# A change to a kernel

A Trainium2 kernel in raw Bass. Each change is traced through the code before it is run; then its result is given, and at the end why.

## The inputs

The reference program's inputs, by name, type and shape:

~~~text
L0_attn_x: float32 [8, 512, 128]
L0_attn_Wq: float32 [128, 128]
L0_attn_Wk: float32 [128, 128]
L0_attn_Wv: float32 [128, 128]
L0_attn_Wo: float32 [128, 128]
L0_attn_bo: float32 [128]
L0_ffn_Wr: float32 [128, 32]
L0_ffn_br: float32 [32]
L0_ffn_Wg_s: float32 [128, 64]
L0_ffn_bg_s: float32 [64]
L0_ffn_Wu_s: float32 [128, 64]
L0_ffn_bu_s: float32 [64]
L0_ffn_Wd_s: float32 [64, 128]
L0_ffn_bd_s: float32 [128]
L0_ffn_Wg: float32 [32, 128, 64]
L0_ffn_bg: float32 [32, 64]
L0_ffn_Wu: float32 [32, 128, 64]
L0_ffn_bu: float32 [32, 64]
L0_ffn_Wd: float32 [32, 64, 128]
L0_ffn_bd: float32 [32, 128]
L1_attn_w_qkv: float32 [128, 384]
L1_attn_w_out: float32 [128, 128]
L1_attn_b_out: float32 [128]
L1_attn_gamma: float32 [128]
L1_attn_beta: float32 [128]
L1_ffn_W1: float32 [8, 128, 512]
L1_ffn_b1: float32 [8, 512]
L1_ffn_W2: float32 [8, 512, 128]
L1_ffn_b2: float32 [8, 128]
L1_ffn_Wr: float32 [128, 8]
L1_ffn_br: float32 [8]
~~~

## The kernel

This version passes the check below. Parts that the changes do not touch are left out, as marked.

~~~python
# ... lines 1 to 4 stand in the diff
ALU = mybir.AluOpType
ACT = mybir.ActivationFunctionType
AX_X = mybir.AxisListType.X
F32 = mybir.dt.float32
F32R = mybir.dt.float32r
BF16 = mybir.dt.bfloat16
U32 = mybir.dt.uint32
P = 128
D = 128
NB, S = 8, 512
NT = S // P
H, HD = 16, 8
E0, K0, I0 = 32, 8, 64
NP = E0 // 2
NPS = NP + 1
E1, I1 = 8, 512
HC = I1 // P
NJ = E1 * HC
# ... lines 23 to 25 left out
NPART = 3
GQ = D // HD
# ... lines 28 to 30 left out
WR1, UP1, DOWN1 = 0, 1, 1 + NJ
NW1 = 2 * NJ + 1
WO = 3
BG, BU, BDS, BR0, B1, B2, BR1 = 0, NPS, 2 * NPS, 2 * NPS + 1, 2 * NPS + 2, 2 * NPS + 2 + NJ, 2 * NPS + 2 + NJ + E1
NBIAS = BR1 + 1
C_ID, C_NEG, C_NEGT, C_SEL0, C_SEL1 = 0, P, 2 * P, 3 * P, 3 * P + NP * P
NCONST = C_SEL1 + E1 * P
C_OSEL = NCONST
NCONST_ALL = C_OSEL + 4 * (HD + 1)
STAGES = ("ffn0", "attn0", "ffn0", "ffn1", "attn1", "ffn1")
FIRST1 = 3
LAG = 3
NH0, NH1 = 5, 4
NHID = 3
# ... lines 45 to 47 left out
QUAD = 4
# ... lines 49 to 51 left out
ROUND = 16
DOWNS = ("down0", "down1", "down2")
TAIL = {
# ... lines 55 to 62 stand in the diff
                        (7, "act", "aT_hi"), (7, "dve", "aT_lo"), (8, "pe", "proj"), (9, "dve", "res")),
    ("attn1", "attn1"): ((0, "pe", "pv_last"), (1, "dve", "half"), (2, "dve", "fin"), (3, "act", "aT_hi"),
                         (4, "dve", "aT_lo"), (6, "pe", "proj"), (7, "dve", "y_norm"), (8, "pool", "y_rstd"), (9, "dve", "y_scale"), (10, "pool", "y_add")),
    ("ffn1", "attn1"): ((0, "pe", "pv_last"), (0, "dve", "half"), (0, "dve", "fin"), (3, "act", "aT_hi"),
# ... lines 67 to 71 left out
PREP = {
    "ffn0": ((6, 7, 9, 10, 10, 10), (11, 11, 12, 12, 13, 14, 15, 16, 16)),
    "attn0": ((0, 0, 1, 3, 3, 3), (5, 5, 6, 6, 7, 8, 9, 11, 11)),
    "ffn1": ((9, 10, 12, 14, 14, 15), (17, 17, 19, 19, 20, 24, 25, 29, 29)),
    "attn1": ((0, 1, 2, 3, 3, 3), (8, 8, 9, 9, 10, 11, 12, 13, 13)),
}
QKV_AT = {
    "ffn0": (None, 11, 11, 11, 12, 12, 12, 13, 14),
    "attn0": (None, 5, 5, 5, 7, 7, 7, 9, 9),
    "ffn1": (14, 17, 17, 18, 19, 19, 20, 21, 21),
    "attn1": (11, 4, 4, 4, 5, 5, 5, 7, 7),
}
FIRST_PUT = {"ffn0": 16, "ffn1": 25}
W1_AT = (10, 12, 14, 16)
PC = 32
NROW = 3
# ... lines 88 to 92 left out
NPAIR = 3
HEAD_ORDER = (0, 2, 1, 3)
ACT_THIRD = (0, 2, 4, 6, 8, 10)
HALF_AT = {"attn0": 13, "attn1": 9}
# ... lines 97 to 100 left out
class Steps:
    def __init__(self, sem, per):
        self.sem, self.per = sem, per
    def begin(self, visit):
        self.base, self.k = visit * self.per, 0
    def mark(self, ins):
        ins.then_inc(self.sem, 1)
# ... lines 108 to 132 left out
def build(nc, x_in, w0, w1, wa, biases, bd3, rows, consts, out, scratch, mixed):
    nc.disable_value_cache = True
    ctx = ExitStack()
    with ctx:
        def sb(name, shape, dt, stack=ctx):
            return stack.enter_context(nc.sbuf_tensor(name, shape, dt))
        def sem(name):
            return ctx.enter_context(nc.semaphore(name))
        x = sb("x", [P, NB * NT, D], F32)
        wa_hi, wa_lo = sb("wa_hi", [P, 2, 4, P], F32R), sb("wa_lo", [P, 2, 4, P], F32R)
        bias = sb("bias", [P, NBIAS], F32)
# ... lines 144 to 157 left out
        yT = sb("yT", [P, S], F32)
        lgT = sb("lgT", [E0, S], F32)
        aff, sel, wgt = (sb(n, [P, NT, E0], F32) for n in ("aff", "sel", "wgt"))
        m8 = sb("m8", [P, NT, 8], F32)
        i8 = sb("i8", [P, NT, 8], U32)
        i8f = sel[:, :, E1:2 * E1]
        iota8 = sb("iota8", [P, NT, 8], F32)
        den = sb("den", [P, 2, NT], F32)
        wparts = sb("wparts", [P, NT, NPART * E0], BF16)
        with ExitStack() as part:
            mem1 = AttnMemory("attn1", lambda name, shape, dt: sb(name, shape, dt, part))
        w0_hi, w0_lo = sb("w0_hi", [P, NW0, P], F32R), sb("w0_lo", [P, NW0, P], F32R)
        aT_mix = mixed_sb
        with ExitStack() as part:
            mem0 = AttnMemory("attn0", lambda name, shape, dt: sb(name, shape, dt, part))
        w1_hi, w1_lo = sb("w1_hi", [P, NW1, P], F32R), sb("w1_lo", [P, NW1, P], F32R)
        with ExitStack() as part:
            stage_w = sb("stage_w", [P, 4, LOAD], F32, part)
            stage_c = sb("stage_c", [P, NCONST_ALL], F32, part)
            stage_bd = sb("stage_bd", [96, 2, D], F32, part)
        with ExitStack() as part:
            gate = sb("gate", [P, 2, S], F32, part)
            prod = sb("prod", [P, 2, S], F32, part)
            hid = sb("hid", [P, NHID, S], F32, part)
# ... lines 182 to 187 stand in the diff
            probs = sb("probs", [P, PRING, QUAD, S], F32, part)
        pair = [ctx.enter_context(nc.psum_tensor(f"pair{i}", [P, 2, S], F32)) for i in range(NPAIR)]
        bank6, bank7 = (ctx.enter_context(nc.psum_tensor(f"bank{i}", [P, S], F32)) for i in (6, 7))
        bank = [pair[i // 2][:, i % 2, :] for i in range(2 * NPAIR)] + [bank6, bank7]
# ... lines 192 to 198 left out
        const_ready, pool_init = sem("const_ready"), sem("pool_init")
# ... lines 200 to 207 left out
        silu_ready, prod_ready, hid_ready = sem("silu_ready"), sem("prod_ready"), sem("hid_ready")
        hi_ready, lo_ready, h_used = sem("hi_ready"), sem("lo_ready"), sem("h_used")
        y_ps, yT_ready, y_tok = sem("y_ps"), sem("yT_ready"), sem("y_tok")
# ... lines 211 to 216 stand in the diff
        scr_w, st_in = sem("scratch_written"), [sem(f"stack_in{g}") for g in range(NQ)]
        init0, init1 = Steps(sem("init0_steps"), 4), Steps(sem("init1_steps"), 3)
        s_ready, s_half, st_half = sem("s_ready"), sem("s_half"), sem("st_half")
# ... lines 220 to 222 left out
        s1_ps, p1_ready, pv1_done = sem("s1_ps"), [sem(f"p1_ready{j}") for j in range(QUAD)], sem("pv1_done")
# ... lines 224 to 238 left out
        w1_hif, w1_lof = (w.rearrange("p a b -> p (a b)") for w in (w1_hi, w1_lo))
        passed = {}
        class Chunk:
            def __init__(self, s, c):
                self.s, self.c, self.kind = s, c, STAGES[s]
                fixed = isinstance(c, int)
                self.first, self.last = fixed and c == 0, fixed and c == NB - 1
                self.very_first = self.first and s == 0
                self.causal = self.kind == "attn0"
                self.layer = 0 if self.causal else 1
                self.mem = {"attn0": mem0, "attn1": mem1}.get(self.kind)
# ... lines 250 to 269 left out
            def half(self):
# ... lines 271 to 279 left out
        def settle(eng):
            if eng.engine not in passed:
                passed[eng.engine] = sem(f"passed{len(passed)}")
            eng.sem_inc(passed[eng.engine], 1)
        def products(eng, o, w_hi_, w_lo_, v_hi, v_lo, start=True, stop=True, **kw):
# ... lines 285 to 287 left out
        def reader(i, ring, n):
            if i >= ring:
                return i - ring + 1
            return max(r for r in range(n) if r % ring == i) + 1 - n
# ... lines 292 to 301 left out
        def run(eng, who, prep, tail_, main, between=None):
# ... lines 303 to 347 left out
        def pe_prep(eng, step, ch):
            w_hi_, w_lo_, blk, ne = (w0_hi, w0_lo, WR0, E0) if ch.kind == "ffn0" else (w1_hi, w1_lo, WR1, E1)
            if step == "turn":
# ... lines 351 to 358 left out
                for t in range(NT):
                    ins = eng.transpose(bank7[:, t * P:(t + 1) * P], xn[:, t, :], ident[:, :])
                ins.then_inc(xnT_ps, 1)
            if step == "logits":
# ... lines 363 to 365 left out
                products(eng, bank7[:, :], w_hi_[:, blk, :], w_lo_[:, blk, :],
                         xnT_hi[:, ch.half, :], xnT_lo[:, ch.half, :]).then_inc(lgT_ps, 1)
            if step == "lg":
                eng.wait_ge(lgT_ready, ch.gf + 1)
                settle(eng)
                for t in range(NT):
                    ins = eng.transpose(bank7[:, t * ne:(t + 1) * ne], lgT[0:ne, t * P:(t + 1) * P], ident[0:ne, 0:ne])
                ins.then_inc(lg_ps, 1)
            if step == "wT":
                st = top0 if ch.kind == "ffn0" else top1
                eng.wait_ge(st.sem, ch.g * st.per + st.per)
                for t in range(NT):
                    ins = eng.transpose(bank7h[0:NPART * ne, t * P:(t + 1) * P], wparts[:, t, 0:NPART * ne], identb)
                ins.then_inc(wT_ps, 1)
# ... lines 380 to 383 left out
            if step in ("q", "k"):
                i = "qk".index(step)
                products(eng, bank7[:, :], wa_hi[:, ch.layer, i, :], wa_lo[:, ch.layer, i, :],
                         xnT_hi[:, ch.half, :], xnT_lo[:, ch.half, :]).then_inc(proj_ps, 1)
            if step == "v":
                for t in range(NT):
                    ts = slice(t * P, (t + 1) * P)
                    ins = products(eng, bank7[:, ts], xnT_hi[:, ch.half, ts], xnT_lo[:, ch.half, ts],
                                   wa_hi[:, ch.layer, 2, :], wa_lo[:, ch.layer, 2, :])
                ins.then_inc(proj_ps, 1)
        def down0(eng, ch, p):
            eng.wait_ge(hi_ready, ch.g * NPS + p + 1)
            eng.wait_ge(lo_ready, ROUND + ch.g * NPS + p + 1)
            if p == 0 and ch.g_positive:
                eng.wait_ge(yT_ready, ch.g)
            products(eng, bank[5][:, :], w0_hi[:, DOWN0 + p, :], w0_lo[:, DOWN0 + p, :],
                     h_hi[:, p % NH0, :], h_lo[:, p % NH0, :], start=(p == 0), stop=False).then_inc(h_used, 1)
            if p == NPS - 1:
                for j in range(NPART):
                    ins = eng.matmul(bank[5][:, :], bd_parts[:, j, :], wT[:, ch.parity, :], start=False, stop=(j == NPART - 1))
                ins.then_inc(y_ps, 1)
        def down1(eng, ch, j):
            e = j // HC
            if j % 2 == 0:
                eng.wait_ge(lo1p_ready, ROUND + ch.g * (NJ // 2) + j // 2 + 1)
            else:
                eng.wait_ge(lo1v_ready, ROUND + ch.g * (NJ // 2) + j // 2 + 1)
            if j % HC == 0:
                eng.wait_ge(ze_ready, ROUND + ch.g * E1 + reader(e, 2, E1))
                if j == 0 and ch.s == FIRST1 and ch.first:
                    eng.wait_ge(yT_ready, ch.gf)
            ybank = bank[5 if e % 2 == 0 else 3]
            products(eng, ybank[:, :], w1_hi[:, DOWN1 + j, :], w1_lo[:, DOWN1 + j, :], h_hi[:, j % NH1, :], h_lo[:, j % NH1, :],
                     start=(j % HC == 0), stop=(j % HC == HC - 1)).then_inc(h1_used, 1)
        def pv0(eng, ch, quad, part):
            if part == 0:
                eng.wait_ge(v_put, NQ * ch.ga + quad + 1)
            if part == 0 and quad % 2 == 0 and not ch.first:
                eng.wait_ge(o_turned, 2 * ch.ga + quad // 2)
            elif part == 0 and quad == 2:
                eng.wait_ge(o_turned, 2 * ch.ga + 1)
            eng.wait_ge(p0_masked, ch.g * NS0 + quad * NF + (2, 4, 5)[part])
            for kb in ((0,), (1, 3), (2,))[part]:
                q0 = kb * P
                for j in range(QUAD):
                    fill = (j // 2, 2 + j // 2, 4)[part]
                    at = (0, P if kb == 1 else 0, 256 * (j // 2))[part]
                    ins = eng.matmul(bank6[PC * j:PC * (j + 1), q0:S], mem0.v_st[:, kb, quad, j, :],
                                     probs0[:, fill, j % 2, at:at + S - q0], start=(quad % 2 == 0 and kb == 0),
                                     stop=(quad % 2 == 1 and kb == 2), skip_group_check=True)
            ins.then_inc(pv0_done, 1)
        def pv1(eng, ch, n):
# ... lines 436 to 440 left out
            for j in range(QUAD):
                eng.wait_ge(p1_ready[j], ROUND + i + 1)
                ins = eng.matmul(bank[5 + quad // 2][PC * j:PC * (j + 1), :], mem1.v_st[:, kb, quad, j, :],
                                 probs[:, n % PRING, j, :], start=(n % 8 == 0), stop=(n % 8 == 7))
            ins.then_inc(pv1_done, 1)
        def pe_tail(eng, step, ch):
            mem = ch.mem
            if step in DOWNS:
                if ch.kind == "ffn0":
                    down0(eng, ch, NPS - LAG + DOWNS.index(step))
                else:
                    down1(eng, ch, NJ - LAG + DOWNS.index(step))
            if step == "y_tok":
# ... lines 454 to 461 stand in the diff
            if step == "pv_last":
                pv1(eng, ch, NS1 - 1)
            if step in ("pv_13", "pv_2"):
                pv0(eng, ch, NQ - 1, 1 if step == "pv_13" else 2)
            if step == "proj":
                eng.wait_ge(aT_lo_ready, ch.ga + 1)
                if ch.kind == "attn1" and not ch.last:
                    eng.wait_ge(x_done, ONE + ch.G)
                elif ch.last or ch.causal and isinstance(ch.c, int) and ch.c == NB - 2:
# ... lines 471 to 473 left out
                for t in range(NT):
                    ts = slice(t * P, (t + 1) * P)
                    ins = products(eng, tail_bank(ch)[:, ts], mem.aT_hi[:, ts], mem.aT_lo[:, ts],
                                   wa_hi[:, ch.layer, WO, :], wa_lo[:, ch.layer, WO, :])
                ins.then_inc(o_ps, 1)
        def pe_ffn0(eng, ch, p):
            base = ROUND + ch.g * NPS
            eng.wait_ge(silu_ready, base + reader(p, 2, NPS))
            xh, xl = xnT_hi[:, ch.half, :], xnT_lo[:, ch.half, :]
            products(eng, bank[p % 2][:, :], w0_hi[:, GATE0 + p, :], w0_lo[:, GATE0 + p, :], xh, xl).then_inc(g_ready, 1)
            if p:
                weight(eng, ch, p - 1)
            eng.wait_ge(prod_ready, ROUND + ch.g * NPS + reader(p, 2, NPS))
            products(eng, bank[2 + p % 2][:, :], w0_hi[:, UP0 + p, :], w0_lo[:, UP0 + p, :],
                     xnT_hi[:, ch.half, :], xnT_lo[:, ch.half, :]).then_inc(u_ready, 1)
            if p >= LAG:
                down0(eng, ch, p - LAG)
        def weight(eng, ch, p):
            if p == 0:
                eng.wait_ge(wT_ready, ch.gf + 1)
            eng.wait_ge(hid_ready, ROUND + ch.g * NPS + (p if p else -1))
            eng.matmul(bank[4][:, :], cbf[0:NPART * E0, C_SEL0 + p * P:C_SEL0 + (p + 1) * P], wT[:, ch.parity, :],
                       start=True, stop=True).then_inc(wb_ready, 1)
# ... lines 497 to 506 stand in the diff
                e = j // HC
                if e == 0:
                    eng.wait_ge(wT_ready, ch.gf + 1)
                eng.wait_ge(rb_ready, ROUND + ch.g * E1 + e)
                eng.matmul(bank[4][:, :], cbf[0:NPART * E1, C_SEL1 + e * P:C_SEL1 + (e + 1) * P],
                           wT[0:NPART * E1, ch.parity, :], start=True, stop=True).then_inc(rb_ps, 1)
            if j >= LAG:
                down1(eng, ch, j - LAG)
# ... lines 515 to 517 left out
        def scores_by_query(eng, ch, f, b, heads):
# ... lines 519 to 525 left out
            for j in heads:
                rows_ = slice(PC * j, PC * j + NROW * HD)
                for i, (qt, at) in enumerate(Q_FILLS[fill][1]):
# ... lines 529 to 531 left out
            for j in heads:
                at, n = ((384, 1), (384, 1), (256, 2), (256, 2), (at0 + 128, 1))[fill]
                ins = eng.matmul(pair[b][:, j % 2, at:at + n * P], identb, neg if n == 1 else neg.unsqueeze(1).broadcast_to([P, 2, P]),
                                 start=False, stop=True, skip_group_check=True)
            ins.then_inc(s_half if first_half else s_ready, 1)
        def scores_by_key(eng, ch, f, b, heads):
# ... lines 538 to 544 left out
            for j in heads:
                rows_ = slice(PC * j, PC * j + NROW * HD + 2)
                for i, (kb, at) in enumerate(K_FILLS[fill][1]):
                    w, at = S - kb * P, at + at0
                    ins = eng.matmul(pair[b][:, j % 2, at:at + w], mem0.k_st[rows_, quad, kb * P:(kb + 1) * P],
                                     mem0.q_st[rows_, quad, kb * P:S], start=(i == 0), stop=True, skip_group_check=True)
            ins.then_inc(st_half if first_half else st_ready, 1)
        def pe_attn0(eng, ch, n):
            quad, fill = n // NF, n % NF
            if n == 0 and ch.first:
                eng.wait_ge(silu_ready, ROUND + ch.gf * NPS)
                eng.wait_ge(prod_ready, ROUND + ch.gf * NPS)
                eng.wait_ge(hid_ready, ROUND + ch.gf * NPS)
# ... lines 558 to 582 left out
        def pe_attn1(eng, ch, n):
# ... lines 584 to 586 left out
            if n == 0 and ch.first:
                eng.wait_ge(ze_ready, ROUND + ch.stages_before("ffn1") * NB * E1)
            for j in HEAD_ORDER:
                rows_ = slice(PC * j, PC * j + NROW * HD)
                eng.wait_ge(p1_ready[j], ROUND + i)
# ... lines 592 to 595 left out
        def act_prep(eng, step, ch):
            ne, br = (E0, BR0) if ch.kind == "ffn0" else (E1, BR1)
            if step == "hi":
                eng.wait_ge(xnT_ps, ONE + ch.G + 1)
                eng.activation(xnT_hi[:, ch.half, :], bank7[:, :], ACT.Copy).then_inc(xnT_hi_ready, 1)
            if step == "lgT":
                eng.wait_ge(lgT_ps, ch.gf + 1)
                eng.activation(lgT[0:ne, :], bank7[0:ne, :], ACT.Identity, bias=bias[0:ne, br:br + 1]).then_inc(lgT_ready, 1)
            if step == "aff":
                eng.wait_ge(lg_ps, ch.gf + 1)
                src = bank7[:, 0:NT * ne].rearrange("p (t e) -> p t e", e=ne)
                eng.activation(aff[:, :, 0:ne], src, ACT.Sigmoid if ch.kind == "ffn0" else ACT.Copy).then_inc(aff_ready, 1)
            if step == "exp" and ch.kind == "ffn1":
                eng.wait_ge(mx_ready, ch.g + 1)
                eng.activation(wgt[:, :, 0:E1], sel[:, :, 0:E1], ACT.Exp).then_inc(e_ready, 1)
            if step == "wT_out":
                eng.wait_ge(wT_ps, ch.gf + 1)
                eng.activation(wT[0:NPART * ne, ch.parity, :], bank7h[0:NPART * ne, 0:S], ACT.Copy).then_inc(wT_ready, 1)
            if step in ("q_hi", "k_hi"):
                i = "qk".index(step[0])
                eng.wait_ge(proj_ps, 3 * ch.ga + i + 1)
                eng.activation(ch.mem.parts[:, i, 0, :], bank7[:, :], ACT.Copy, scale=SCALE if i == 0 else 1.0).then_inc(hi_cut, 1)
            if step == "v_out":
                eng.wait_ge(proj_ps, 3 * ch.ga + 3)
                eng.wait_ge(v_put, NQ * ch.ga)
                eng.activation(ch.mem.v_tok[:, :, :, :, :].rearrange("p t q h d -> p (t q h d)"), bank7[:, :], ACT.Copy).then_inc(v_ready, 1)
        def act_tail(eng, step, ch):
            mem = ch.mem
            if step == "y_out":
                eng.wait_ge(y_ps, ch.g + 1)
                eng.activation(yT[:, :], bank[5][:, :], ACT.Identity, bias=bias[:, BDS:BDS + 1]).then_inc(yT_ready, 1)
            if step == "aT_hi":
# ... lines 628 to 631 left out
                eng.activation(mem.aT_hi[:, :], (mixed_sb if ch.causal else mem.aT)[:, :], ACT.Copy).then_inc(aT_hi_ready, 1)
        def act_ffn0(eng, ch, p):
            def hi_part(q):
                eng.wait_ge(hid_ready, ROUND + ch.g * NPS + q + 1)
                eng.wait_ge(h_used, ROUND + ch.g * NPS + reader(q, NH0, NPS))
                eng.activation(h_hi[:, q % NH0, :], hid[:, q % NHID, :], ACT.Copy).then_inc(hi_ready, 1)
            eng.wait_ge(g_ready, ch.g * NPS + p + 1)
            eng.wait_ge(prod_ready, ROUND + ch.g * NPS + reader(p, 2, NPS))
            eng.activation(gate[:, p % 2, :], bank[p % 2][:, :], ACT.Silu, bias=bias[:, BG + p:BG + p + 1]).then_inc(silu_ready, 1)
            if p >= 1:
                hi_part(p - 1)
            if ch.s == FIRST1 - 1 and p in W1_AT:
                i = W1_AT.index(p)
                eng.wait_ge(w1_in, 16 * (NW1_LOADS * ch.c + i + 1))
                eng.activation(w1_hif[:, bass.ds((NW1_LOADS * ch.c + i) * LOAD1, LOAD1)], stage_w1[:, :], ACT.Copy).then_inc(w1_hi_done, 1)
            if p == NPS - 1:
                hi_part(p)
        def act_ffn1(eng, ch, j):
            if j == 0 and ch.s == FIRST1 and ch.first:
                eng.wait_ge(lo_ready, ROUND + ch.gf * NPS)
                eng.wait_ge(h_used, ROUND + ch.gf * NPS - LAG)
            if j % HC == 2:
                e = j // HC
# ... lines 655 to 673 stand in the diff
                eng.wait_ge(x_done, ONE + ch.s * NB)
            if quad or not ch.first:
                eng.wait_ge(pv0_done, 3 * (NQ * ch.g + quad - 1) + 1 + fill // 2)
            eng.wait_ge(st_ready, ch.g * NS0 + n + 1)
            eng.activation(probs0[:, fill, :, :], pair[(2 * n + 1) % NPAIR][:, :, :], ACT.Exp).then_inc(p0_full, 1)
        def act_attn1(eng, ch, n):
            i = ch.g * NS1 + n
            if n == 0 and ch.first:
                eng.wait_ge(x_done, ONE + ch.s * NB)
            eng.wait_ge(pv1_done, ROUND + i - PRING + 1)
            for j in HEAD_ORDER:
                if j in act_heads(n):
                    eng.wait_ge(s1_ps, i * QUAD + HEAD_ORDER.index(j) + 1)
                    eng.activation(probs[:, n % PRING, j, :], bank[j][:, :], ACT.Relu).then_inc(p1_ready[j], 1)
        def dve_prep(eng, step, ch):
            if step == "ln":
# ... lines 690 to 696 left out
                settle(eng)
# ... lines 698 to 700 left out
                st.mark(eng.tensor_scalar(ve[:, :], mv[:, :, 1], LN_EPS, None, ALU.add))
            if step == "xn":
# ... lines 703 to 706 left out
                if before is not None and before.kind == "attn1":
# ... lines 708 to 712 left out
            if step == "lo":
                eng.wait_ge(xnT_hi_ready, ch.G + 1)
                eng.tensor_tensor(xnT_lo[:, ch.half, :], bank7[:, :], xnT_hi[:, ch.half, :].bitcast(F32),
                                  ALU.subtract).then_inc(xnT_lo_ready, 1)
# ... lines 717 to 726 left out
            if step == "q_lo":
                eng.wait_ge(hi_cut, 2 * ch.ga + 1)
                eng.scalar_tensor_tensor(ch.mem.parts[:, 0, 1, :], bank7[:, :], SCALE, ch.mem.parts[:, 0, 0, :].bitcast(F32),
                                         ALU.mult, ALU.subtract).then_inc(lo_cut, 1)
            if step == "k_lo":
                eng.wait_ge(hi_cut, 2 * ch.ga + 2)
                eng.tensor_tensor(ch.mem.parts[:, 1, 1, :], bank7[:, :], ch.mem.parts[:, 1, 0, :].bitcast(F32),
                                  ALU.subtract).then_inc(lo_cut, 1)
# ... lines 735 to 770 left out
        def top1_a(eng, ch):
# ... lines 772 to 776 left out
            for t in range(NT):
                v = st.mark(eng.max(m8[:, t, :], aff[:, t, 0:E1]))
            eng.wait_ge(st.sem, v)
            settle(eng)
            for t in range(NT):
                v = st.mark(eng.max_index(i8[:, t, :], m8[:, t, :], aff[:, t, 0:E1]))
# ... lines 783 to 788 left out
            v = st.mark(eng.tensor_tensor(r, r, bc(m8[:, :, 0:1]), ALU.mult))
            v = st.mark(eng.tensor_tensor(w, w, bc(m8[:, :, 1:2]), ALU.mult))
            eng.wait_ge(st.sem, v)
            v = st.mark(eng.tensor_tensor(r, r, w, ALU.add))
# ... lines 793 to 795 left out
            eng.tensor_tensor(r, r, bc(den[:, 0, :].unsqueeze(2)), ALU.subtract).then_inc(mx_ready, 1)
        def top1_b(eng, ch):
            st = top1
            w = wgt[:, :, 0:E1]
            eng.wait_ge(e_ready, ch.g + 1)
            v = st.mark(eng.tensor_reduce(den[:, 0, :], w, AX_X, ALU.add))
# ... lines 802 to 804 left out
            v = st.mark(eng.tensor_tensor(w, w, over_experts(den[:, 1, :].unsqueeze(2)), ALU.mult))
            eng.wait_ge(st.sem, v)
            weight_parts(eng, st, E1)
            st.end()
        def combine(eng, ch, e):
# ... lines 810 to 828 stand in the diff
                cols = bass.ds((NW1_LOADS * ch.c + i) * LOAD1, LOAD1)
                eng.wait_ge(w1_hi_done, NW1_LOADS * ch.c + i + 1)
                eng.tensor_tensor(w1_lof[:, cols], stage_w1[:, :], w1_hif[:, cols].bitcast(F32), ALU.subtract).then_inc(w1_lo_done, 1)
            eng.wait_ge(silu_ready, ROUND + ch.g * NPS + p + 1)
            eng.wait_ge(u_ready, ch.g * NPS + p + 1)
            eng.wait_ge(hid_ready, ROUND + ch.g * NPS + reader(p, 2, NPS))
            settle(eng)
            eng.scalar_tensor_tensor(prod[:, p % 2, :], bank[2 + p % 2][:, :], bias[:, BU + p:BU + p + 1],
                                     gate[:, p % 2, :], ALU.add, ALU.mult).then_inc(prod_ready, 1)
            eng.wait_ge(prod_ready, ROUND + ch.g * NPS + p + 1)
            eng.wait_ge(lo_ready, ROUND + ch.g * NPS + reader(p, NHID, NPS))
            if p < NP:
                eng.wait_ge(wb_ready, ch.g * NP + p + 1)
# ... lines 842 to 857 stand in the diff
        def take_half(eng, ch, half):
            mem, n = ch.mem, 2 * ch.ga + half
            if ch.causal:
                eng.wait_ge(pv0_done, 3 * (NQ * ch.g + 2 * half + 2))
                src = bank6
            else:
                eng.wait_ge(pv1_done, ROUND + ch.g * NS1 + (2 * half + 2) * NT)
                src = bank[5 + half]
# ... lines 866 to 871 left out
            else:
                eng.tensor_scalar(rden[:, 0, :, :], o[:, :, :, HD], KERN_EPS, None, ALU.add).then_inc(eps_added, 1)
                eng.wait_ge(eps_added, 2 * ch.g + half + 1)
                eng.reciprocal(rden[:, 1, :, :], rden[:, 0, :, :]).then_inc(rden_ready, 1)
            eng.wait_ge(rden_ready, n + 1)
            if half == 0:
                eng.wait_ge(aT_ready, ch.ga)
            eng.tensor_tensor(
                mem.attn[:, :, 16 * half:16 * half + 16].rearrange("p n (g d) -> p n g d", d=HD), o[:, :, :, 0:HD],
                rden[:, 1, :, :].unsqueeze(3).broadcast_to([P, NBLK, 2, HD]), ALU.mult).then_inc(attn_ready, 1)
        def finish(eng, ch):
            mem = ch.mem
            eng.wait_ge(attn_ready, 2 * ch.ga + 2)
            if ch.causal:
                eng.wait_ge(perm_out, 64 * ch.g)
                dst = mem.aT[:, :].rearrange("p (q n b) -> p n b q", q=GQ, b=2)
            else:
                eng.wait_ge(aT_lo_ready, ch.ga)
                dst = mem.aT[:, :]
            eng.transpose(dst, mem.attn[:, :, :].rearrange("p n c -> p (n c)")).then_inc(aT_ready, 1)
# ... lines 892 to 931 left out
        def dve_attn1(eng, ch, n):
# ... lines 933 to 936 left out
            for j in HEAD_ORDER:
                if j not in act_heads(n):
                    eng.wait_ge(s1_ps, i * QUAD + HEAD_ORDER.index(j) + 1)
                    eng.tensor_scalar(probs[:, n % PRING, j, :], bank[j][:, :], 0.0, None, ALU.max).then_inc(p1_ready[j], 1)
        def dve_tail(eng, step, ch):
            if step == "combine":
                combine(eng, ch, E1 - 1)
            if step == "x_up":
                eng.wait_ge(y_tok, ch.gf + 1)
                settle(eng)
                eng.scalar_tensor_tensor(xs_of(ch), bank6[:, :].rearrange("p (t d) -> p t d", d=D), 0.5, xs_of(ch),
                                         ALU.mult, ALU.add).then_inc(x_done, 1)
# ... lines 949 to 952 left out
            if step == "aT_lo":
                eng.wait_ge(aT_hi_ready, ch.ga + 1)
                eng.tensor_tensor(ch.mem.aT_lo[:, :], (mixed_sb if ch.causal else ch.mem.aT)[:, :],
                                  ch.mem.aT_hi[:, :].bitcast(F32), ALU.subtract).then_inc(aT_lo_ready, 1)
            ob = tail_bank(ch)[:, :].rearrange("p (t d) -> p t d", d=D)
            if step == "res" and ch.causal:
                eng.wait_ge(o_ps, ch.ga + 1)
                eng.wait_ge(x_biased, ch.ga + 1)
                eng.tensor_tensor(xs_of(ch), ob, xs_of(ch), ALU.add).then_inc(x_done, 1)
            if step == "y_norm":
# ... lines 963 to 967 left out
                v = st.mark(eng.tensor_tensor(xk, ob, xk, ALU.add))
# ... lines 969 to 972 left out
                settle(eng)
# ... lines 974 to 976 left out
                eng.tensor_scalar(y_ve[:, :], y_mv[:, :, 1], LN_EPS, None, ALU.add).then_inc(y_var, 1)
            if step == "y_scale":
                xk = mem1.xk[:, ch.parity, :, :]
                eng.wait_ge(y_rstd_ready, ch.g + 1)
                for t in range(NT):
                    v = tail.mark(eng.tensor_scalar(xk[:, t, :], xk[:, t, :], y_mv[:, t, 0:1], y_rstd[:, t:t + 1],
                                                    ALU.subtract, ALU.mult))
                tail.end()
        def pool_prep(eng, step, ch):
# ... lines 986 to 988 left out
            if step == "keep":
                eng.wait_ge(ln_steps.sem, ch.G * 13 + 13)
                if not ch.first:
                    eng.wait_ge(x_done, ONE + ch.G - 1)
                eng.tensor_tensor(mem1.xk[:, ch.parity, :, :], xn[:, :, :], row_of(1), ALU.add).then_inc(kept, 1)
            if step == "put":
# ... lines 995 to 1000 stand in the diff
            if step == "y_add":
                eng.wait_ge(tail.sem, 13 * ch.g + 13)
                xk = mem1.xk[:, ch.parity, :, :]
                eng.tensor_tensor(xk, xk, row_of(2), ALU.mult).then_inc(y_scaled, 1)
                eng.wait_ge(y_scaled, ch.g + 1)
                eng.wait_ge(x_biased, ch.ga + 1)
                eng.tensor_tensor(xs_of(ch), xs_of(ch), xk, ALU.add).then_inc(x_done, 1)
        def put_values(eng, ch, quad):
# ... lines 1009 to 1012 left out
            if quad == 0 and ch.first:
                init = init0 if ch.causal else init1
                eng.wait_ge(init.sem, init.per)
            if not ch.first and ch.causal:
                eng.wait_ge(pv0_done, 3 * (NQ * (ch.g - 1) + quad + 1))
            elif not ch.first:
                eng.wait_ge(pv1_done, ROUND + (ch.g - 1) * NS1 + (quad + 1) * NT)
            settle(eng)
            at = VC * (quad % 2)
            eng.tensor_copy(ch.mem.v_st[:, :, quad, :, at:at + HD], ch.mem.v_tok[:, :, quad, :, :]).then_inc(v_put, 1)
        def pool_attn(eng, ch, slot):
            if slot == BIAS_AT:
                eng.wait_ge(ln_steps.sem, ch.G * 13 + 13)
                eng.tensor_tensor(xs_of(ch), xs_of(ch), row_of(0 if ch.causal else 3), ALU.add).then_inc(x_biased, 1)
# ... lines 1027 to 1029 left out
            if slot == put_at[-1] and not ch.first:
# ... lines 1031 to 1033 left out
        def mask(eng, ch, n):
            fill = n % NF
            eng.wait_ge(p0_full, ch.g * NS0 + n + 1)
            settle(eng)
# ... lines 1038 to 1043 left out
        def pool_main(eng, ch, slot):
            if ch.kind == "ffn0":
                p = slot
                eng.wait_ge(hi_ready, ch.g * NPS + p + 1)
                eng.tensor_tensor(h_lo[:, p % NH0, :], hid[:, p % NHID, :], h_hi[:, p % NH0, :].bitcast(F32),
                                  ALU.subtract).then_inc(lo_ready, 1)
            elif ch.kind == "ffn1":
# ... lines 1051 to 1058 stand in the diff
            eng.wait_ge(st_in[NQ - 1], 32 * ch.ga)
            for i in range(2):
                for part in range(2):
# ... lines 1062 to 1066 left out
        def read_stacks(eng, ch, g):
            if g == 0:
                eng.wait_ge(scr_w, 32 + (ch.ga + 1) * 2 * NROW * 16)
            if not ch.first and ch.causal:
                eng.wait_ge(st_ready, (ch.g - 1) * NS0 + (g + 1) * NF)
            elif not ch.first:
                eng.wait_ge(s1_ps, ((ch.g - 1) * NS1 + (g + 1) * NT) * QUAD)
            for i, st in enumerate((ch.mem.q_st, ch.mem.k_st)):
                src = stacks[i, g * QUAD:(g + 1) * QUAD, :, :].rearrange("h r s -> (h r) s")
                eng.dma_start(st[:, g, :].bitcast(F32), src).then_inc(st_in[g], 16)
        def mix_heads(eng, ch):
            eng.wait_ge(aT_ready, ch.ga + 1)
            settle(eng)
# ... lines 1080 to 1083 left out
            settle(eng)
            eng.wait_ge(aT_lo_ready, ch.ga)
            settle(eng)
            eng.dma_start(mixed_sb[:, :].rearrange("p (h r) -> p h r", h=H),
                          mixed[bass.ds(ch.ga, 1), :, :].rearrange("g (h d) (q r) -> g (d q) h r", d=HD, q=GQ)[0]).then_inc(mix_in, 16)
        def max_rows(eng, ch, quad):
            eng.wait_ge(neg_max.sem, 3 * (NQ * ch.g + quad + 1))
            for i in range(2):
                for b in range(4):
                    dst = mem0.q_st[NROW * HD + i:P:PC, quad, :].rearrange("h (t b s) -> h t b s", b=4, s=PC)[:, :, b, :]
                    at = PC * b + QUAD * i
                    eng.dma_start(dst.bitcast(F32), mem0.mxT[at:at + QUAD, :, :]).then_inc(m_in[quad], 16)
# ... lines 1096 to 1129 left out
        def _(eng):
            eng.dma_start(x[:, :, :], x_in).then_inc(x_in_sem, 16)
            eng.dma_start(stage_c[:, :], consts).then_inc(small_in, 16)
            eng.dma_start(bias[:, :], biases).then_inc(small_in, 16)
# ... lines 1134 to 1136 left out
            for i, src in enumerate((mixed_sb, mem0.aT)):
                eng.dma_start(stacks[i, :, NROW * HD:PC, :], src[:, :]).then_inc(scr_w, 16)
            for n, (src, _, _, cols) in enumerate(loads):
# ... lines 1140 to 1154 left out
            with eng.Fori(0, NB) as c:
                eng.wait_ge(x_done, ONE + s * NB + c + 1)
                eng.dma_start(out[:, bass.ds(c * NT, NT), :], x[:, bass.ds(c * NT, NT), :]).then_inc(out_sem, 16)
# ... lines 1158 to 1164 stand in the diff
            eng.memset(mem0.aT[:, :], 1.0).then_inc(zeroed, 1)
            eng.wait_ge(pool_init, 1)
            run(eng, "pool", pool_prep, pool_tail, pool_main)
        @block.scalar
        def _(eng):
            for counts in (silu_ready, rb_ready, hid1_ready, p1_ready[0], p1_ready[1]):
                eng.sem_inc(counts, ROUND)
            eng.wait_ge(small_in, 64)
            eng.activation(ident[:, :], stage_c[:, C_ID:C_ID + P], ACT.Copy).then_inc(const_ready, 1)
            eng.activation(cbf[:, :], stage_c[:, 0:NCONST], ACT.Copy).then_inc(const_ready, 1)
            for n, (_, hi, _, cols) in enumerate(loads):
                eng.wait_ge(w_in[n % 4], 16 * (n // 4 + 1) + (16 * QUAD if n == len(loads) - 1 else 0))
                eng.activation(hi, stage_w[:, n % 4, 0:cols], ACT.Copy).then_inc(w_hi_done, 1)
            eng.wait_ge(w_lo_done, len(loads))
            def main(eng, ch, slot):
                if ch.kind == "ffn0":
                    act_ffn0(eng, ch, slot)
                elif ch.kind == "ffn1":
                    act_ffn1(eng, ch, slot)
                elif ch.kind == "attn1":
                    act_attn1(eng, ch, slot)
                else:
                    act_attn0(eng, ch, slot)
            run(eng, "act", act_prep, act_tail, main)
        @block.vector
# ... lines 1190 to 1196 stand in the diff
            bd_steps.begin(0)
            for j in range(NPART):
                src = stage_bd[:, 0, :] if j == 0 else stage_bd[:, 1, :]
                v = bd_steps.mark(eng.tensor_copy(bd_parts[:, j, :], src))
                eng.wait_ge(bd_steps.sem, v)
                if j < NPART - 1:
                    v = bd_steps.mark(eng.tensor_tensor(stage_bd[:, 1, :], src, bd_parts[:, j, :], ALU.subtract))
                    eng.wait_ge(bd_steps.sem, v)
# ... lines 1205 to 1210 stand in the diff
            eng.wait_ge(x_in_sem, 16)
            eng.wait_ge(w_lo_done, len(loads))
            def ones(s):
                if s + 1 < len(STAGES) and STAGES[s + 1] == "attn1":
# ... lines 1215 to 1229 left out
            def values_ones(st, mem):
                for half in range(2):
                    at = VC * half + HD
                    st.mark(eng.memset(mem.v_st[:, :, half:NQ:2, :, at:at + 1], 1.0))
            def main(eng, ch, slot):
                if ch.kind == "ffn0":
                    dve_ffn0(eng, ch, slot)
                elif ch.kind == "ffn1":
                    dve_ffn1(eng, ch, slot)
                elif ch.kind == "attn1":
# ... lines 1240 to 1243 left out
        @block.tensor
        def _(eng):
            for counts in (xnT_ps,):
# ... lines 1247 to 1253 stand in the diff
                    pe_ffn0(eng, ch, slot)
                elif ch.kind == "ffn1":
                    pe_ffn1(eng, ch, slot)
                elif ch.kind == "attn1":
# ... lines 1258 to 1261 left out
def _layout(i):
# ... lines 1263 to 1269 left out
    w1 = np.concatenate([
        pad(f["L1_ffn_Wr"], P), cols(f["L1_ffn_W1"]), f["L1_ffn_W2"].reshape(NJ, P, D).transpose(1, 0, 2).reshape(P, -1)], 1)
# ... lines 1272 to 1311 left out
~~~

## The check

Each version is built for the chip and then run in the instruction-level simulator with its race detector on. The run must end, and the outputs must be finite and agree with the reference within bounds. A version can fail by a data race, a semaphore race, a deadlock, NaN or inf, wrong values, a read of memory that it has not written, or a refusal by the build. The simulator fills memory that was never written with NaN and refuses most reads of bytes that still belong to an earlier tile. The race detector takes semaphore waits and drains, with what follows from them, as order. Queue order serves between TensorE's matmuls and transposes, except in the row-tile case below; on another engine it does not order a compute instruction's write after an earlier compute instruction's read, whatever the distance. It also counts as data races, when nothing orders them, two engines on one PSUM bank and 32-partition quadrant, reads included; two matmuls from different row tiles of one tiling mode into one bank and quadrant; and two Pool instructions in which different Q7 cores both read or both write the same 16 partitions, the cores being counted from each operand's start partition. A wait on an engine's compute instruction covers its earlier compute instructions. Most reads of SBUF or PSUM bytes last written under another tensor's name are refused, padding included.

## Change 1, to the kernel above

~~~diff
--- before.py
+++ after.py
@@ -1,4 +1,5 @@
 from contextlib import ExitStack
+import itertools
 import numpy as np
 import concourse.bass as bass
 from concourse import mybir
@@ -55,8 +56,8 @@
     ("ffn0", "ffn0"): ((0, "pe", "down0"), (1, "pe", "down1"), (2, "pe", "down2"), (3, "act", "y_out"), (4, "pe", "y_tok"), (5, "dve", "x_up")),
     ("attn0", "ffn0"): ((0, "pe", "down0"), (0, "pe", "down1"), (0, "pe", "down2"), (0, "act", "y_out"), (1, "pe", "y_tok"), (1, "dve", "x_up")),
     ("ffn1", "ffn0"): ((0, "pe", "down0"), (1, "pe", "down1"), (2, "pe", "down2"), (3, "act", "y_out"), (5, "pe", "y_tok"), (6, "dve", "x_up")),
-    ("ffn1", "ffn1"): ((0, "pe", "down0"), (1, "pe", "down1"), (2, "pe", "down2"), (3, "dve", "combine"), (5, "pe", "y_tok"), (6, "dve", "x_up")),
-    ("attn1", "ffn1"): ((0, "pe", "down0"), (0, "pe", "down1"), (0, "pe", "down2"), (0, "dve", "combine"), (0, "pe", "y_tok"), (0, "dve", "x_up")),
+    ("ffn1", "ffn1"): ((0, "pe", "down0"), (1, "pe", "down1"), (2, "pe", "down2"), (1, "pool", "add_6"), (3, "dve", "combine"), (4, "pool", "add_7"), (5, "pe", "y_tok"), (6, "dve", "x_up")),
+    ("attn1", "ffn1"): ((0, "pe", "down0"), (0, "pe", "down1"), (0, "pe", "down2"), (0, "pool", "add_6"), (0, "dve", "combine"), (0, "pool", "add_7"), (0, "pe", "y_tok"), (0, "dve", "x_up")),
     ("attn0", "attn0"): ((0, "pe", "pv_13"), (1, "pe", "pv_2"), (2, "dve", "half"), (3, "dve", "fin"),
                          (10, "act", "aT_hi"), (10, "dve", "aT_lo"), (13, "pe", "proj"), (14, "dve", "res")),
     ("ffn0", "attn0"): ((0, "pe", "pv_13"), (0, "pe", "pv_2"), (0, "dve", "half"), (0, "dve", "fin"),
@@ -182,6 +183,7 @@
             h_hi, h_lo = sb("h_hi", [P, NH0, S], F32R, part), sb("h_lo", [P, NH0, S], F32R, part)
             stage_w1 = sb("stage_w1", [P, LOAD1], F32, part)
         rb, zed = gate, prod
+        nb1, b2f = sb("nb1", [P, NJ], F32), sb("b2f", [P, E1], F32)
         with ExitStack() as part:
             probs0 = sb("probs0", [P, NF, 2, S], F32, part)
         with ExitStack() as part:
@@ -211,6 +213,7 @@
         x_done = sem("x_done")
         u1_ready, hid1_ready, hi1a_ready, hi1v_ready, lo1p_ready, lo1v_ready, h1_used = map(sem, (
             "u1_ready", "hid1_ready", "hi1a_ready", "hi1v_ready", "lo1p_ready", "lo1v_ready", "h1_used"))
+        b2_ps, b2_folded = sem("b2_ps"), sem("b2_folded")
         rb_ps, rb_ready, ze_ready, acc_ready = map(sem, ("rb_ps", "rb_ready", "ze_ready", "acc_ready"))
         proj_ps, hi_cut, lo_cut, v_ready = map(sem, ("proj_ps", "hi_cut", "lo_cut", "v_ready"))
         v_put, zeroed = sem("v_put"), sem("zeroed")
@@ -454,8 +457,10 @@
                 if ch.kind == "ffn0":
                     eng.wait_ge(yT_ready, ch.g + 1)
                 else:
-                    eng.wait_ge(acc_ready, ROUND + ch.g * E1 + E1)
+                    eng.wait_ge(acc_ready, ROUND + (ch.g + 1) * (E1 - 1))
                 eng.wait_ge(x_done, ONE + ch.G)
+                if ch.s == FIRST1 - 1 and ch.last or ch.s == FIRST1 and ch.first:
+                    eng.wait_ge(b2_folded, 1)
                 for t in range(NT):
                     ins = eng.transpose(bank6[:, t * P:(t + 1) * P], yT[:, t * P:(t + 1) * P], ident[:, :])
                 ins.then_inc(y_tok, 1)
@@ -497,10 +502,17 @@
         def pe_ffn1(eng, ch, j):
             if j == 0 and ch.s == FIRST1 and ch.first:
                 eng.wait_ge(w1_lo_done, ONE + NW1_LOADS * NB)
+                for e in range(E1):
+                    shifted = range(e * HC + 1, (e + 1) * HC, 2)
+                    for i, (k, w) in enumerate(itertools.product(shifted, (w1_hi, w1_lo))):
+                        ins = eng.matmul(bank6[:, e:e + 1], w[:, DOWN1 + k, :].bitcast(F32), bias[:, B1 + k:B1 + k + 1],
+                                         start=(i == 0), stop=(i == HC - 1))
+                ins.then_inc(b2_ps, 1)
                 eng.wait_ge(silu_ready, ROUND + ch.gf * NPS)
                 eng.wait_ge(prod_ready, ROUND + ch.gf * NPS)
                 eng.wait_ge(hid_ready, ROUND + ch.gf * NPS)
-            eng.wait_ge(hid1_ready, ROUND + ch.g * NJ + reader(j, 3, NJ))
+            behind = reader(j, 3, NJ) - 1
+            eng.wait_ge(lo1v_ready if behind % 2 else hid1_ready, ROUND + ch.g * (NJ // 2) + behind // 2 + 1)
             products(eng, bank[j % 3][:, :], w1_hi[:, UP1 + j, :], w1_lo[:, UP1 + j, :],
                      xnT_hi[:, ch.half, :], xnT_lo[:, ch.half, :]).then_inc(u1_ready, 1)
             if j % HC == 1:
@@ -655,19 +667,16 @@
                 eng.wait_ge(rb_ps, ch.g * E1 + e + 1)
                 eng.wait_ge(ze_ready, ROUND + ch.g * E1 + reader(e, 2, E1))
                 eng.activation(rb[:, e % 2, :], bank[4][:, :], ACT.Copy).then_inc(rb_ready, 1)
-            eng.wait_ge(u1_ready, ch.g * NJ + j + 1)
-            q = reader(j, NHID, NJ) - 1
-            if q % 2 == 0:
-                eng.wait_ge(lo1p_ready, ROUND + ch.g * (NJ // 2) + q // 2 + 1)
-            else:
-                eng.wait_ge(lo1v_ready, ROUND + ch.g * (NJ // 2) + q // 2 + 1)
-            eng.activation(hid[:, j % NHID, :], bank[j % 3][:, :], ACT.Relu, bias=bias[:, B1 + j:B1 + j + 1]).then_inc(hid1_ready, 1)
             if j % 2 == 0:
+                i, half = j // 2, NJ // 2
+                eng.wait_ge(u1_ready, ch.g * NJ + j + 1)
+                eng.wait_ge(lo1p_ready, ROUND + ch.g * half + reader(i, NHID, half))
+                eng.activation(hid[:, i % NHID, :], bank[j % 3][:, :], ACT.Relu, bias=bias[:, B1 + j:B1 + j + 1]).then_inc(hid1_ready, 1)
                 if j == 0 and ch.s == FIRST1 and ch.first:
                     eng.wait_ge(h_used, ROUND + ch.gf * NPS)
-                eng.wait_ge(hid1_ready, ROUND + ch.g * NJ + j + 1)
+                eng.wait_ge(hid1_ready, ROUND + ch.g * half + i + 1)
                 eng.wait_ge(h1_used, ROUND + ch.g * NJ + reader(j, NH1, NJ))
-                eng.activation(h_hi[:, j % NH1, :], hid[:, j % NHID, :], ACT.Copy).then_inc(hi1a_ready, 1)
+                eng.activation(h_hi[:, j % NH1, :], hid[:, i % NHID, :], ACT.Copy).then_inc(hi1a_ready, 1)
         def act_attn0(eng, ch, n):
             quad, fill = n // NF, n % NF
             if n == 0 and ch.first:
@@ -810,19 +819,20 @@
             n = ch.g * E1 + e
             eng.wait_ge(h1_used, ROUND + (ch.g * E1 + e + 1) * HC)
             eng.wait_ge(rb_ready, ROUND + ch.g * E1 + e + 1)
-            eng.wait_ge(acc_ready, ROUND + ch.g * E1 + e)
+            if e > 2:
+                eng.wait_ge(acc_ready, ROUND + ch.g * (E1 - 1) + e - 2)
             ybank = bank[5 if e % 2 == 0 else 3]
             dst = yT[:, :] if e == 0 else zed[:, e % 2, :]
             if e == 0:
                 eng.wait_ge(y_tok, ch.gf)
             settle(eng)
-            eng.scalar_tensor_tensor(dst, ybank[:, :], bias[:, B2 + e:B2 + e + 1], rb[:, e % 2, :],
+            eng.scalar_tensor_tensor(dst, ybank[:, :], b2f[:, e:e + 1], rb[:, e % 2, :],
                                      ALU.add, ALU.mult).then_inc(ze_ready, 1)
+        def add_expert(eng, ch, e):
             eng.wait_ge(ze_ready, ROUND + ch.g * E1 + e + 1)
-            if e == 0:
-                eng.sem_inc(acc_ready, 1)
-            else:
-                eng.tensor_tensor(yT[:, :], yT[:, :], dst, ALU.add).then_inc(acc_ready, 1)
+            eng.wait_ge(acc_ready, ROUND + ch.g * (E1 - 1) + e - 1)
+            settle(eng)
+            eng.tensor_tensor(yT[:, :], yT[:, :], zed[:, e % 2, :], ALU.add).then_inc(acc_ready, 1)
         def dve_ffn0(eng, ch, p):
             if ch.s == FIRST1 - 1 and p in W1_AT:
                 i = W1_AT.index(p)
@@ -842,16 +852,21 @@
                 eng.tensor_tensor(hid[:, p % NHID, :], bank[4][:, :], prod[:, p % 2, :], ALU.mult).then_inc(hid_ready, 1)
             else:
                 eng.tensor_copy(hid[:, p % NHID, :], prod[:, p % 2, :]).then_inc(hid_ready, 1)
+        def fold_bias(eng):
+            eng.wait_ge(b2_ps, 1)
+            eng.tensor_tensor(b2f[:, :], bank6[:, 0:E1], bias[:, B2:B2 + E1], ALU.add).then_inc(b2_folded, 1)
         def dve_ffn1(eng, ch, j):
             if j % 2 == 1:
                 if j == 1 and ch.s == FIRST1 and ch.first:
                     eng.wait_ge(h_used, ROUND + ch.gf * NPS)
-                eng.wait_ge(hid1_ready, ROUND + ch.g * NJ + j + 1)
+                    fold_bias(eng)
+                floor = nb1[:, j:j + 1]
+                eng.wait_ge(u1_ready, ch.g * NJ + j + 1)
                 eng.wait_ge(h1_used, ROUND + ch.g * NJ + reader(j, NH1, NJ))
-                eng.tensor_copy(h_hi[:, j % NH1, :], hid[:, j % NHID, :]).then_inc(hi1v_ready, 1)
+                eng.tensor_scalar(h_hi[:, j % NH1, :], bank[j % 3][:, :], floor, None, ALU.max).then_inc(hi1v_ready, 1)
                 eng.wait_ge(hi1v_ready, ch.g * (NJ // 2) + j // 2 + 1)
-                eng.tensor_tensor(h_lo[:, j % NH1, :], hid[:, j % NHID, :], h_hi[:, j % NH1, :].bitcast(F32),
-                                  ALU.subtract).then_inc(lo1v_ready, 1)
+                eng.scalar_tensor_tensor(h_lo[:, j % NH1, :], bank[j % 3][:, :], floor, h_hi[:, j % NH1, :].bitcast(F32),
+                                         ALU.max, ALU.subtract).then_inc(lo1v_ready, 1)
             d = j - LAG - 1
             if d >= 0 and d % HC == HC - 1:
                 combine(eng, ch, d // HC)
@@ -995,6 +1010,8 @@
                 for quad in range(NQ):
                     put_values(eng, ch, quad)
         def pool_tail(eng, step, ch):
+            if step[:4] == "add_":
+                add_expert(eng, ch, int(step[4]))
             if step == "y_rstd":
                 eng.wait_ge(y_var, ch.g + 1)
                 eng.tensor_tensor(y_rstd[:, :], y_ve[:, :], mhalf[:, :], ALU.pow).then_inc(y_rstd_ready, 1)
@@ -1051,8 +1068,10 @@
                 j = slot
                 if j % 2 == 0:
                     eng.wait_ge(hi1a_ready, ch.g * (NJ // 2) + j // 2 + 1)
-                    eng.tensor_tensor(h_lo[:, j % NH1, :], hid[:, j % NHID, :], h_hi[:, j % NH1, :].bitcast(F32),
+                    eng.tensor_tensor(h_lo[:, j % NH1, :], hid[:, j // 2 % NHID, :], h_hi[:, j % NH1, :].bitcast(F32),
                                       ALU.subtract).then_inc(lo1p_ready, 1)
+                elif j % HC == 1 and j >= 3 * HC:
+                    add_expert(eng, ch, j // HC - 2)
             else:
                 pool_attn(eng, ch, slot)
         def write_stacks(eng, ch):
@@ -1158,7 +1177,7 @@
             eng.wait_ge(out_sem, 16 * NB)
         @block.gpsimd
         def _(eng):
-            for counts in (lo_ready, lo1p_ready):
+            for counts in (lo_ready, lo1p_ready, acc_ready):
                 eng.sem_inc(counts, ROUND)
             eng.memset(mhalf[:, :], -0.5).then_inc(pool_init, 1)
             eng.memset(mixed_sb[:, :], 0.0).then_inc(zeroed, 1)
@@ -1190,7 +1209,7 @@
         def _(eng):
             for counts in (x_done, w1_lo_done):
                 eng.sem_inc(counts, ONE)
-            for counts in (prod_ready, hid_ready, ze_ready, acc_ready, lo1v_ready, p1_ready[2], p1_ready[3]):
+            for counts in (prod_ready, hid_ready, ze_ready, lo1v_ready, p1_ready[2], p1_ready[3]):
                 eng.sem_inc(counts, ROUND)
             eng.wait_ge(small_in, 64)
             bd_steps = Steps(sem("bd_steps"), 2 * NPART - 1)
@@ -1205,6 +1224,7 @@
             bd_steps.end()
             for e in range(E1):
                 eng.memset(iota8[:, :, e], float(e)).then_inc(const_ready, 1)
+            eng.tensor_scalar(nb1[:, :], bias[:, B1:B1 + NJ], -1.0, None, ALU.mult).then_inc(const_ready, 1)
             for n, (_, hi, lo, cols) in enumerate(loads):
                 eng.wait_ge(w_hi_done, n + 1)
                 eng.tensor_tensor(lo, stage_w[:, n % 4, 0:cols], hi.bitcast(F32), ALU.subtract).then_inc(w_lo_done, 1)
@@ -1247,7 +1267,7 @@
                 eng.sem_inc(counts, ONE)
             for counts in (h_used, h1_used, pv1_done):
                 eng.sem_inc(counts, ROUND)
-            eng.wait_ge(const_ready, 2 + E1)
+            eng.wait_ge(const_ready, 2 + E1 + 1)
             eng.wait_ge(w_lo_done, len(loads))
             def main(eng, ch, slot):
                 if ch.kind == "ffn0":
~~~

### Trace

1. The diff in order.
- `import itertools`.
- `TAIL`: Pool steps `add_6` and `add_7` in both rows whose previous stage is ffn1.
- Memory: `nb1` [P,32] F32 (128 bytes per partition) and `b2f` [P,8] F32 (32 bytes), allocated on `ctx` after the `gate` part closes.
- Semaphores `b2_ps` and `b2_folded`.
- `y_tok`: new `acc_ready` count, plus a `b2_folded` wait.
- `pe_ffn1`: fold matmuls into `bank6`; a new wait for the `bank[j % 3]` ring.
- `act_ffn1`: only even j use `hid`, slot `i % NHID`.
- `combine`: reads `b2f`; the addition moves to Pool in `add_expert`.
- DVE: `fold_bias`, and odd j read PSUM directly with floor `nb1`.
- Pool: `add_*` steps, and `hid` index `j // 2`.
- Init: `acc_ready` offset moves to gpsimd; the `nb1` write increments `const_ready`; the PE wait becomes 2+E1+1.

2. Tail and Pool schedule. Main calls need odd `j % HC == 1` and j >= 12: j=13 adds e=1, 17 adds 2, 21 adds 3, 25 adds 4, 29 adds 5. The tail adds 6 and 7. That makes seven additions per chunk, matching `ROUND + (ch.g + 1) * (E1 - 1)`. `acc_ready` is incremented only on Pool after the move, its offset included.

3. Is the `zed` ring protected? `combine` e=3 waits for ROUND+7g+1, the addition of e=1, before writing slot 1. e=7 waits for 7g+5, the addition of e=5. In the next chunk e=0 waits `y_tok`, and that transpose waited for all seven additions. Both `yT` and the slots are free by then. `add_expert` waits on `ze_ready` for its input and on `acc_ready` e-1 for its own previous write, so Pool read-after-write is ordered too.

4. The PSUM ring. j=3: `reader`=1, behind=0, giving `hid1_ready` ROUND+16g+1, the ACT read of j=0. j=4: behind=1, giving `lo1v_ready` ROUND+16g+1, the second DVE read. j=0: r=30, reader=-1, behind=-2, giving ROUND+16g, all previous even reads. j=2: r=29, behind=-3, giving ROUND+16g-1, the fifteenth odd read. Each is the last reader of that bank.

5. The `hid` ring. Even j=6 has i=3, reader(3,3,16)=1, and waits for Pool's first `lo1p_ready`. For i=0, r=15 gives reader 0, the whole previous chunk. Pool reads the same `j // 2 % NHID`. ACT's copy waits for its own Relu through `ROUND + ch.g * half + i + 1`. These agree.

6. The algebra and the fold matmul. relu(u+b) = max(u,-b)+b, so the odd blocks leave W2ᵀb for the bias. For e=0, `shifted` is 1 and 3; with hi and lo that is i=0..3, start at 0 and stop at 3. The output is one fp32 column. A later column's start clears bits over the bank but not data, per the Trainium skill's PSUM page, and each group is already complete. The values survive.

7. `bank6` ownership around the fold. The earlier `x_up` on DVE precedes the `w1_lo_done` increments of the last ffn0 chunk, and PE waits for all of them. `fold_bias` waits `b2_ps`; the next `bank6` write is the `y_tok` of stage 2's last chunk at slot 5, which waits `b2_folded`. DVE reaches the fold at j=1 and needs nothing from slot 5. No cycle shows. `b2f` is read from j=7 on, after the own-engine wait on `hi1v_ready` at j=1, which follows the fold.

8. Operands: `tensor_scalar` with a [P,1] F32 scalar and `scalar_tensor_tensor` each take one PSUM tensor, SBUF outputs are on DVE, and Pool's addition is all SBUF. Legal by the Trainium skill's PSUM rule of at most one PSUM tensor input for VectorE.

9. Where do `nb1` and `b2f` lie? `with ExitStack() as part:` regions release their memory on exit, and the code relies on it: `mem0` is followed by `w1_hi`, loaded only in stage 2; `mem1` is followed by `w0_hi`. After `w1_lo` comes a part beginning with `stage_w`, released, then a part beginning with `gate`, released, and then `nb1, b2f = sb(...)` on `ctx`. Every allocation from `w1_lo` to there is printed, so nothing moves the top. `nb1` therefore starts at the byte after `w1_lo`, exactly where `stage_w` and `gate` start. It takes bytes 0..127 of `stage_w[:, 0]` and of `gate[:, 0]`; `b2f` takes bytes 128..159. Later parts are pushed beyond them, but the earlier two are not.

10. Is the init write ordered against `stage_w` slot 0? DVE has passed `eng.wait_ge(small_in, 64)`, the `bd_steps` waits, then memsets and `eng.tensor_scalar(nb1[:, :], ...)`. Its first `eng.wait_ge(w_hi_done, n + 1)` comes after. The slot 0 load signals `w_in[0]`, on which DVE has not waited there, and `small_in` says nothing of it: the Trainium skill's DMA page makes only the DMA's own completion semaphore an order. Could the sync queue hold the load until `nb1` is written? The load lines are partly left out, but the first load's own semaphore is `w_in`, and an order through `const_ready` is nowhere printed except on PE. ACT's read `eng.activation(hi, stage_w[:, n % 4, 0:cols], ...)` for n=0 waits only `w_in`, so it is unordered with DVE's write as well. At least two unordered pairs on the same 128 bytes result.

11. Further on, ffn0's `gate[:, p % 2, :]` Silu writes overwrite `nb1`, so the floor at ffn1 j=1 would be read from bytes last written as `gate`. In ffn1 `rb` is `gate`: `rb[:, 0, :]` covers `b2f` columns too, so the biases are destroyed even if init went well. That is a refused read, but far later than step 10.

12. Semaphore `const_ready`: ACT 2, DVE 8+1, total 11, equal to PE's 2+E1+1. Closed for the printed waiter.

13. Weighing. The ring, count and fold arithmetic hold. The address overlap holds on every schedule. Its first consequence is at initialisation, where the `nb1` write meets the `stage_w` load and ACT's read with nothing ordering them: a data race is forecast. Next most likely is refusal of a read of bytes under another name, at ACT's first weight copy if `nb1` lands between load and copy, otherwise at the first `floor` read.

Verdict before the run: it fails with a data race (chance of passing: 5 in 100).

### Result

The version failed with a data race.

~~~text
RaceCondition: Single-core race (core 0)
WRITE(nb1) without proper synchronization with prior op WRITE(stage_w) that updates w_in0 to 16, but this WRITE only waited on w_in0 >= 0. The prior op is SDMA packets on HWDGE queue of SP (qSPDynamicHW) engines 0,1,2,3,4,5,6,7,8,9,10,11,12,13,14,15 (#7 on engine 0).
Prior Instruction I-60 :  SP DMACopy out=[dt.float32@stage_w_set:[[4096, 128], [1, 1024]]] in=[dt.float32@in_w0_dram_set:[[6656, 128], [1, 1024]]] queue=qSPDynamicHW mode=Copy oob_is_err=True cce_op=AluOpType.bypass single_packet=False ant_dge_precooked=True  update:S[w_in0]+=16
Current Instruction I-6780 : DVE TensorScalarPtr out=[dt.float32@nb1_set:[[32, 128], [1, 32]]] in=[dt.float32@bias_set+36:[[77, 128], [1, 32]], -1] op0=AluOpType.mult reverse0=False op1=AluOpType.bypass reverse1=False apply_transpose=False is_tensor_scalar_addr=False is_scalar_tensor_tensor=False is_tensor_tensor_scan=False negate_second_output=False  update:S[const_ready]++1
~~~

## Trying a fix

Steps 9 and 10 found it: `nb1` starts where `stage_w` does, and DVE's write waited on `w_in0 >= 0` while the load updates it to 16. Step 11 adds `gate` over both tensors. Both need lasting bytes; `bias` columns that nothing else needs cost no space.

~~~diff
--- before.py
+++ after.py
@@ -184,5 +184,4 @@
             stage_w1 = sb("stage_w1", [P, LOAD1], F32, part)
         rb, zed = gate, prod
-        nb1, b2f = sb("nb1", [P, NJ], F32), sb("b2f", [P, E1], F32)
         with ExitStack() as part:
             probs0 = sb("probs0", [P, NF, 2, S], F32, part)
@@ -827,5 +826,5 @@
                 eng.wait_ge(y_tok, ch.gf)
             settle(eng)
-            eng.scalar_tensor_tensor(dst, ybank[:, :], b2f[:, e:e + 1], rb[:, e % 2, :],
+            eng.scalar_tensor_tensor(dst, ybank[:, :], bias[:, B2 + e:B2 + e + 1], rb[:, e % 2, :],
                                      ALU.add, ALU.mult).then_inc(ze_ready, 1)
         def add_expert(eng, ch, e):
@@ -855,5 +854,5 @@
         def fold_bias(eng):
             eng.wait_ge(b2_ps, 1)
-            eng.tensor_tensor(b2f[:, :], bank6[:, 0:E1], bias[:, B2:B2 + E1], ALU.add).then_inc(b2_folded, 1)
+            eng.tensor_tensor(bias[:, B2:B2 + E1], bias[:, B2:B2 + E1], bank6[:, 0:E1], ALU.subtract).then_inc(b2_folded, 1)
         def dve_ffn1(eng, ch, j):
             if j % 2 == 1:
@@ -861,5 +860,5 @@
                     eng.wait_ge(h_used, ROUND + ch.gf * NPS)
                     fold_bias(eng)
-                floor = nb1[:, j:j + 1]
+                floor = bias[:, B1 + j:B1 + j + 1]
                 eng.wait_ge(u1_ready, ch.g * NJ + j + 1)
                 eng.wait_ge(h1_used, ROUND + ch.g * NJ + reader(j, NH1, NJ))
@@ -1225,5 +1224,6 @@
             for e in range(E1):
                 eng.memset(iota8[:, :, e], float(e)).then_inc(const_ready, 1)
-            eng.tensor_scalar(nb1[:, :], bias[:, B1:B1 + NJ], -1.0, None, ALU.mult).then_inc(const_ready, 1)
+            odd = bias[:, B1 + 1:B1 + NJ:2]
+            eng.tensor_scalar(odd, odd, -1.0, None, ALU.mult).then_inc(const_ready, 1)
             for n, (_, hi, lo, cols) in enumerate(loads):
                 eng.wait_ge(w_hi_done, n + 1)
~~~

The negation follows `small_in` at 64. PE reads the negated columns after `const_ready` at 11, and DVE's floors follow through `u1_ready`. ACT uses even `B1` columns only. The matmuls now sum negated biases, so `subtract` restores the sign. No space or count is added. The risks are the stepped write in place, and faults in the fold or the moved additions that the early race hid; left-out lines leave some doubt about those. Chance of passing: 77 in 100.

The patched version passed the check.

The pass confirms that the negated `bias` columns and the folded `B2` columns carry the values with no race in the simulator; the patched version was not run on a chip. The patch cures the fault, since neither value lies in reused bytes, and keeps the change's split of work. It gives up the original odd `B1` and `B2` values. The first try's "columns that nothing else needs" is false: PE's fold reads `bias[:, B1 + k:B1 + k + 1]`, hence `subtract`.

## Why change 1 failed

Memory released at a part's exit may be given to a later tensor, and the code relies on it. A lasting tensor allocated there shares bytes with the earlier parts, whatever their later use. The Trainium skill's DMA page adds that only a DMA's completed semaphore shows that its data has landed.

Before the change, the printed code allocated no lasting SBUF tensor after the `stage_w` and `gate` parts, and the biases stayed in `bias`.

A chip would be harmed too: the load or the `nb1` write can destroy the other's data, and the later `gate` and `rb` writes overwrite `nb1` and `b2f` in any case (not run).

The trace in hindsight. The forecast was right: step 9 found the shared address and step 10 the missing wait. Step 13 is wrong in its "otherwise" for one order: if the `nb1` write lands after ACT's copy of slot 0, the first refused read would be DVE's own `eng.tensor_tensor(lo, stage_w[:, n % 4, 0:cols], ...)` for n=0, which follows that write in program order and comes long before any `floor` read.

The pair of ACT's first weight copy with the `nb1` write (step 10) and the later overwriting by `gate` and `rb` (step 11) follow from the code but were not run. The patched version has neither, since both sets of values now lie in `bias`. Its pass supports the ring and count reasoning of steps 2 to 5 in the simulator, and the fold of steps 6 and 7 with the sign turned round. Step 10 touched left-out load lines but rested on the printed waits.

To carry over. When a change adds a long-lived tensor after `with ExitStack() as part:` regions that have closed, check which earlier tensors share any of its bytes, and whether every read and write of them, start-up loads still in flight included, is ordered outside the new tensor's life.
